# A change to a kernel

A Trainium2 kernel in raw Bass. Each change is traced through the code before it is run; then its result is given, and at the end why.

## The inputs

From the reference program:

~~~python
kernel_name = 'mk_audio_tower_d2_tok_audfeat768_r4_44afe1'
~~~

The reference program's inputs, by name, type and shape:

~~~text
x: float32 [64, 64, 192]
L0_tok_Wq: float32 [8, 16]
L0_tok_bq: float32 [8]
L0_tok_Wkv: float32 [16, 16]
L0_tok_bkv: float32 [8]
L0_attn_ln_w: float32 [192]
L0_attn_ln_b: float32 [192]
L0_attn_W_in: float32 [192, 1030]
L0_attn_conv_w: float32 [640, 1, 4]
L0_attn_conv_b: float32 [640]
L0_attn_A_log: float32 [6]
L0_attn_D: float32 [6]
L0_attn_dt_bias: float32 [6]
L0_attn_norm_w: float32 [384]
L0_attn_W_out: float32 [384, 192]
L0_ffn_w_fc: float32 [192, 6144]
L0_ffn_w_proj: float32 [6144, 192]
L0_ffn_w_gate: float32 [192, 8]
L1_attn_W_qkv: float32 [192, 576]
L1_attn_b_qkv: float32 [576]
L1_ffn_Wg: float32 [3, 192]
L1_ffn_W1: float32 [3, 192, 768]
L1_ffn_b1: float32 [3, 768]
L1_ffn_W2: float32 [3, 768, 192]
L1_ffn_b2: float32 [3, 192]
~~~

## The kernel

This version passes the check below. Parts that the changes do not touch are left out, as marked.

~~~python
from contextlib import ExitStack
import concourse.bass as bass
import numpy as np
from concourse import mybir
F32 = mybir.dt.float32
BF16 = mybir.dt.bfloat16
F32R = mybir.dt.float32r
I32 = mybir.dt.int32
U32 = mybir.dt.uint32
ALU = mybir.AluOpType
ACT = mybir.ActivationFunctionType
AX_X = mybir.AxisListType.X
P = 128
BLK = 32
D = 192
HD = 96
N_TOK = 2048
TILES = N_TOK // P
FR, FR2 = 16, 8
NH, HP = 6, 64
DI = NH * HP
DS = 128
CONV = DI + 2 * DS
KC = 4
NIN = 2 * DI + 2 * DS + NH
SB = 512
# ... lines 27 to 33 left out
def constant_table():
# ... lines 35 to 54 left out
    at, n = {}, 0
    for name, a in parts.items():
        at[name] = (n, a.shape[1])
        n += a.shape[1]
    return np.concatenate([a.astype(np.float32) for a in parts.values()], axis=1), at
PARAMS = [("bq", 1), ("bkv", 1), ("ln_w", 2), ("ln_b", 2), ("conv_w", 20), ("conv_b", 5), ("skip", 3), ("norm_w", 3),
          ("b_qk", 4), ("A_log", NH), ("dt_bias", NH), ("bq_row", P), ("b_v", D), ("wq", 64), ("wk", 64), ("wv", 64)]
def param_places():
    at, n = {}, 0
    for name, w in PARAMS:
        at[name] = (n, w)
        n += w
    return at, n
class Tile:
    def __init__(self, k, odd):
        self.k, self.odd, self.i = k, odd, k * 2 + odd
def pipelined(eng, n, stages, depth, straight=False, steps=2):
    first = depth + 1
    first += (n - first) % steps
    def step(t, turn=0):
        for lag, stage in stages:
            i = t - lag
            if 0 <= i and (i < n or not isinstance(turn, int)):
                stage(Tile(turn * (steps // 2) + i // 2, i % 2))
    if straight or first >= n:
        for t in range(n + depth - 1):
            step(t)
        return
    for t in range(first):
        step(t)
    with eng.Fori(0, (n - first) // steps) as turn:
        for t in range(first, first + steps):
            step(t, turn)
    for t in range(n, n + depth - 1):
        step(t)
def need(eng, sem, value):
    if not (isinstance(value, int) and value <= 0):
        eng.wait_ge(sem, value)
def need_alone(eng, m, *counts):
    counts = [(sem, value if isinstance(value, int) else eng.snap(value)) for sem, value in counts]
    if not all(isinstance(value, int) for _, value in counts):
        eng.wait_ge(m.loaded, 16)
    for sem, value in counts:
        need(eng, sem, value)
def after_first(eng, sem, turn, value):
    if not (isinstance(turn, int) and turn == 0):
        eng.wait_ge(sem, value)
def build(nc, dram):
    with ExitStack() as ctx:
        def sb(name, shape, dt=F32):
            return ctx.enter_context(nc.sbuf_tensor(name, shape, dt))
        m = Memory(nc, ctx, sb)
        ps = ctx.enter_context(nc.psum_tensor("psum", [P, 8, 512], F32))
        banks = [ps[:, n, :] for n in range(8)]
        with ExitStack() as early:
            s = SsmMemory(nc, early)
            with ExitStack() as inputs:
                s.hold_inputs(inputs)
                merge_frames(nc, dram, m, s, banks)
                project_in(nc, dram, m, s, banks)
# ... lines 115 to 117 left out
        with ExitStack() as late:
            w = ExpertMemory(nc, late)
            w.load(nc, dram)
            with ExitStack() as first:
                w.hold_first(nc, first)
                dispatch(nc, m, banks, 1, E1, 2 * TILES, m.pick[:, :], m.slot1, m.expert1, m.token1, T1, w)
# ... lines 124 to 127 left out
            choose_one(nc, m, banks)
            dispatch(nc, m, banks, 2, E2, TILES, m.pick2[:, :], None, m.expert2, m.token2, T2, None, m.score2, m.score_slot, m.out_row)
            experts(nc, m, ps, 2, E2, T2, m.expert2, m.token2, dram["x2"], dram["out"], [w.w1_high, w.w1_low], w.w2, w.b2, ACT.Gelu,
                    (w.w2_loaded, 32), (dram["h4"], m.score_slot, m.out_row))
class Memory:
    def __init__(self, nc, ctx, sb):
        table, at = constant_table()
# ... lines 135 to 137 left out
        self.n_early = sum(at["after"][:1])
        self.c = {n: self.const[:, a:a + w] for n, (a, w) in at.items()}
        self.p = {n: self.param[:, a:a + w] for n, (a, w) in places.items()}
        self.h = sb("h", [P, TILES, D])
        self.dt = sb("dt", [P, TILES * NH])
        self.dt_a = sb("dt_a", [P, TILES * NH])
# ... lines 144 to 146 left out
        self.w_gate = sb("w_gate", [HD, 2, E1])
        self.w_fc_low = sb("w_fc_low", [HD, E1 * 2 * HID], F32R)
        self.w_fc = self.w_fc_low[:, :].bitcast(F32)
        self.w_qkv = sb("w_qkv", [HD, 2, 3 * D])
        self.wg = sb("wg", [HD, 2, E2])
# ... lines 152 to 163 left out
        self.w_in_loaded = ctx.enter_context(nc.semaphore("w_in_loaded"))
# ... lines 165 to 170 left out
class ExpertMemory:
    def __init__(self, nc, ctx):
        self.w_proj = ctx.enter_context(nc.sbuf_tensor("w_proj", [P, E1 * HC * D], F32))
        self.w1_low = ctx.enter_context(nc.sbuf_tensor("w1_low", [HD + 1, E2 * 2 * HID], F32R))
# ... lines 175 to 184 left out
    def hold_first(self, nc, ctx):
        self.w_fc_high = ctx.enter_context(nc.sbuf_tensor("w_fc_high", [HD, E1 * 2 * HID], F32R))
    def hold_second(self, nc, ctx):
        self.w1_high = ctx.enter_context(nc.sbuf_tensor("w1_high", [HD + 1, E2 * 2 * HID], F32R))
        self.w2 = ctx.enter_context(nc.sbuf_tensor("w2", [P, E2 * HC * D], F32))
        self.b2 = ctx.enter_context(nc.sbuf_tensor("b2", [1, E2 * D], F32))
class SsmMemory:
    def __init__(self, nc, ctx):
        def sb(name, shape):
            return ctx.enter_context(nc.sbuf_tensor(name, shape, F32))
        self.nc, self.semaphores = nc, []
        self.xbc = sb("xbc", [P, 5, N_TOK])
        self.sz = sb("sz", [P, 3, N_TOK])
# ... lines 198 to 205 stand in the diff
def merge_frames(nc, dram, m, s, banks):
    with ExitStack() as ctx:
        def sb(name, shape, dt=F32):
            return ctx.enter_context(nc.sbuf_tensor(name, shape, dt))
        def sem(name):
            return s.semaphore(name)
        c, p = m.c, m.p
        G = 64
        x = s.sz[:, :, :].rearrange("p c t -> p (c t)").rearrange("p (i h d) -> p i h d", i=TILES, h=2)
        w_qk = sb("w_qk", [P, 2, G])
        wq_sc = sb("wq_scaled", [P, G])
# ... lines 217 to 232 stand in the diff
        w_in = s.xbc[0:HD, :, :].rearrange("p c t -> p (c t)")[:, 0:2 * NIN].rearrange("p (c n) -> p c n", c=2)
        st = sb("bn_sums", [P, 2, 6])
# ... lines 235 to 258 stand in the diff
            @block.sync
            def _(sp):
                sp.dma_start(m.const[:, 0:m.n_early], dram["const"][:, 0:m.n_early]).then_inc(early, 16)
                for i in range(TILES):
                    sp.dma_start(x[:, i, :, :], x_rows[i:i + 1, :, :, :].rearrange("a p h d -> (a p) h d")).then_inc(x_in[i], 16)
                sp.dma_start(m.const[:, m.n_early:], dram["const"][:, m.n_early:]).then_inc(m.loaded, 16)
                sp.dma_start(m.w_fc, dram["w_fc"]).then_inc(m.w_fc_loaded, 16)
                sp.dma_start(m.w_qkv[:, :, :], dram["w_qkv"].rearrange("(c p) n -> p c n", p=HD)).then_inc(m.w_qkv_loaded, 16)
                sp.dma_start(m.wg[:, :, :], dram["wg"].rearrange("(c p) e -> p c e", p=HD)).then_inc(m.wg_loaded, 16)
            @block.tensor
# ... lines 269 to 277 stand in the diff
                    for ch in range(3):
                        for half in range(2):
                            last = nc.tensor.matmul(ps_qk[t.odd][half * G:half * G + G, ch, :], x[:, t.i, half, ch * G:(ch + 1) * G],
                                                    w_qk[:, :, :].rearrange("p w n -> p (w n)"), start=True, stop=True)
                    last.then_inc(qk_mm, 1)
                def score(t):
                    pe.wait_ge(qk_ev, t.i + 1)
                    need(pe, s_min, t.i)
                    for ch in range(3):
                        for half in range(2):
                            at = slice(half * G, half * G + G)
                            last = nc.tensor.matmul(ps_s[at, :], qk[at, t.odd, ch, 0:G], qk[at, t.odd, ch, G:2 * G], start=ch == 0, stop=ch == 2)
                    last.then_inc(s_mm, 1)
                def turn_probs(t):
                    if t.i == 0:
                        pe.wait_ge(wv_ev, 1)
                    pe.wait_ge(p_norm, t.i + 1)
# ... lines 295 to 305 stand in the diff
                    for half in range(2):
                        last = nc.tensor.matmul(ps_o[half * G:half * G + G, :], ct[:, t.odd, half * G:half * G + G], x[:, t.i, half, :], start=True, stop=True)
# ... lines 308 to 326 stand in the diff
                act.dma_start(w_in, dram["w_in"].rearrange("(c p) n -> p c n", p=HD)).then_inc(m.w_in_loaded, 16)
                act.dma_start(m.w_out[:, :, :], dram["w_out"].rearrange("(c p) n -> p c n", p=P)).then_inc(m.w_out_loaded, 16)
                act.dma_start(m.w_gate[:, :, :], dram["w_gate"].rearrange("(c p) e -> p c e", p=HD)).then_inc(m.w_gate_loaded, 16)
                act.wait_ge(early, 16)
                act.activation(hb[:, 0:1], c["ones"][:, 0:1], ACT.Exp)
                act.wait_ge(params, 16)
                act.wait_ge(wv_mm, 1)
                act.activation(wv_t[:, :], ps_wv, ACT.Identity).then_inc(wv_ev, 1)
                def exponent(t):
                    act.wait_ge(s_min, t.i + 1)
                    need(act, p_norm, t.i - 1)
                    act.activation(pr[:, t.odd, :], s_m[:, t.odd, :], ACT.Exp, bias=least[:, t.odd:t.odd + 1], scale=-1.0,
                                   accum_out=rs[:, t.odd, 0:1]).then_inc(p_exp, 1)
                def take_probs(t):
                    act.wait_ge(pt_mm, t.i + 1)
                    need(act, c_mm, t.i - 1)
                    act.activation(pt[:, t.odd, :], ps_pt, ACT.Identity).then_inc(pt_ev, 1)
                def take_h(t):
# ... lines 345 to 363 stand in the diff
                dve.wait_ge(params, 16)
                sel = c["frame_sel"]
# ... lines 366 to 380 stand in the diff
                    nc.vector.tensor_tensor(qk[:, t.odd, :, :], ps_qk[t.odd], b_qk[:, :, :].rearrange("p w n -> p (w n)").unsqueeze(1).to_broadcast([P, 3, 2 * G]),
                                            ALU.add).then_inc(qk_ev, 1)
                def bar_and_least(t):
                    dve.wait_ge(s_mm, t.i + 1)
                    need(dve, p_exp, t.i - 1)
                    nc.vector.tensor_tensor_reduce(s_m[:, t.odd, :], ps_s, c["group_bar"], 1.0, 3e38, ALU.add, ALU.min,
                                                   least[:, t.odd:t.odd + 1]).then_inc(s_min, 1)
                def invert(t):
                    dve.wait_ge(p_exp, t.i + 1)
                    nc.vector.reciprocal(rs[:, t.odd, 1:2], rs[:, t.odd, 0:1]).then_inc(r_inv, 1)
                def normalise(t):
                    dve.wait_ge(r_inv, t.i + 1)
# ... lines 393 to 402 stand in the diff
                    nc.vector.tensor_tensor(ct[:, t.odd, :].rearrange("p (h n) -> p h n", h=2), ps_c.rearrange("p (h n) -> p h n", h=2),
                                            wq_sc[:, :].unsqueeze(1).to_broadcast([P, 2, G]), ALU.add).then_inc(c_ev, 1)
                def sum_rows(t):
                    dve.wait_ge(h_out, t.i + 1)
# ... lines 407 to 452 stand in the diff
            return ctx.enter_context(nc.sbuf_tensor(name, shape, dt))
        def sem(name):
            return s.semaphore(name)
        p = m.p
        n_dt = TILES * NH
        mag, ex, one_ex, ln1, back = (sb(n, [P, n_dt]) for n in ("dt_mag", "dt_exp", "dt_one_exp", "dt_log", "dt_back"))
        e_a = sb("exp_A", [P, NH])
        pre = sb("conv_out", [P, 5, SB])
        mag_done, exp_done, one_done, log_done, back1, back2, back3, sp_done, ea_done, a_done = (sem(n) for n in (
            "dt_mag_ready", "dt_exp_ready", "dt_one_exp_ready", "dt_log_ready", "dt_rounded", "dt_lost_ready",
            "dt_log_mended", "dt_softplus_ready", "exp_A_ready", "dt_A_ready"))
        proj, gate_out, tap3, taps, conv_silu = (sem(n) for n in ("projected", "gate_ready", "last_tap_done", "taps_done", "conv_ready"))
        chunks = [("conv", 0, 3), ("conv", 1, 4), ("gate", 0, 0), ("conv", 2, 5), ("conv", 3, 6), ("gate", 1, 1), ("conv", 4, 7), ("gate", 2, 2)]
        at = {(kind, c): n for n, (kind, c, _) in enumerate(chunks)}
        bank_of = {"conv": banks[0:5], "gate": banks[5:8]}
        with nc.Block() as block:
            @block.tensor
            def _(pe):
                def superblock(j):
                    for kind, c, ch in chunks:
                        if kind == "conv":
                            after_first(pe, taps, j, 3 * (5 * (j - 1) + c + 1))
                        else:
# ... lines 476 to 482 stand in the diff
                with pe.Fori(1, N_TOK // SB) as j:
                    superblock(j)
            @block.scalar
            def _(act):
                act.activation(e_a[:, :], p["A_log"], ACT.Exp).then_inc(ea_done, 1)
                act.wait_ge(mag_done, 1)
                act.activation(ex[:, :], mag[:, :], ACT.Exp, scale=-1.0).then_inc(exp_done, 1)
                act.wait_ge(one_done, 1)
                act.activation(ln1[:, :], one_ex[:, :], ACT.Ln).then_inc(log_done, 1)
# ... lines 492 to 494 left out
                def first_tap(j, c):
                    act.wait_ge(proj, 8 * j + at["conv", c] + 1)
                    after_first(act, conv_silu, j, 5 * (j - 1) + c + 1)
                    act.activation(pre[:, c, :], banks[c][:, :], ACT.Identity, bias=p["conv_b"][:, c:c + 1],
                                   scale=p["conv_w"][:, 4 * c + 3:4 * c + 4]).then_inc(tap3, 1)
                def silu(j, c):
                    act.wait_ge(taps, 3 * (5 * j + c + 1))
                    act.activation(s.xbc[:, c, bass.ds(j * SB, SB)], pre[:, c, :], ACT.Silu).then_inc(conv_silu, 1)
                def gate(j, c):
                    act.wait_ge(proj, 8 * j + at["gate", c] + 1)
                    act.activation(s.sz[:, c, bass.ds(j * SB, SB)], banks[5 + c][:, :], ACT.Silu).then_inc(gate_out, 1)
# ... lines 506 to 520 left out
                with act.Fori(1, N_TOK // SB) as j:
                    superblock(j)
            @block.vector
            def _(dve):
                nc.vector.scalar_tensor_tensor(mag[:, :], m.dt[:, :], -1.0, m.dt[:, :], ALU.mult, ALU.max).then_inc(mag_done, 1)
                dve.wait_ge(exp_done, 1)
                nc.vector.tensor_scalar(one_ex[:, :], ex[:, :], 1.0, None, ALU.add).then_inc(one_done, 1)
                dve.wait_ge(one_done, 1)
                nc.vector.tensor_scalar(back[:, :], one_ex[:, :], -1.0, None, ALU.add).then_inc(back1, 1)
                dve.wait_ge(back1, 1)
                nc.vector.tensor_tensor(mag[:, :], ex[:, :], back[:, :], ALU.subtract).then_inc(back2, 1)
                dve.wait_ge(back2, 1)
                dve.wait_ge(log_done, 1)
                nc.vector.tensor_tensor(one_ex[:, :], ln1[:, :], mag[:, :], ALU.add).then_inc(back3, 1)
                dve.wait_ge(back3, 1)
                nc.vector.scalar_tensor_tensor(m.dt[:, :], m.dt[:, :], 0.0, one_ex[:, :], ALU.max, ALU.add).then_inc(sp_done, 1)
                dve.wait_ge(sp_done, 1)
                dve.wait_ge(ea_done, 1)
                nc.vector.scalar_tensor_tensor(m.dt_a[:, :].rearrange("p (i h) -> p i h", h=NH), m.dt[:, :].rearrange("p (i h) -> p i h", h=NH), -1.0,
                                               e_a[:, :].unsqueeze(1).to_broadcast([P, TILES, NH]), ALU.mult, ALU.mult).then_inc(a_done, 1)
                def superblock(j):
                    for c in range(5):
                        full = pre[:, c, :].rearrange("p (b t) -> p b t", t=BLK)
                        src = banks[c][:, :].rearrange("p (b t) -> p b t", t=BLK)
                        for back_by in range(1, KC):
# ... lines 546 to 549 left out
                            nc.vector.scalar_tensor_tensor(full[:, :, back_by:], src[:, :, :BLK - back_by], p["conv_w"][:, 4 * c + 3 - back_by:4 * c + 4 - back_by],
                                                           full[:, :, back_by:], ALU.mult, ALU.add).then_inc(taps, 1)
                superblock(0)
                with dve.Fori(1, N_TOK // SB) as j:
                    superblock(j)
def state_space(nc, dram, m, s, ps):
    with ExitStack() as ctx:
        def sb(name, shape, dt=F32):
            return ctx.enter_context(nc.sbuf_tensor(name, shape, dt))
        def sem(name):
            return s.semaphore(name)
        c, p = m.c, m.p
        xb = sb("xbc_tile", [P, 2, 5, P])
        a_upto = sb("dt_a_upto", [P, 2, NH, BLK])
        ex = sb("decays", [P, 2, NH, BLK])
        gm = sb("bc_masked", [P, 2, P])
        mix = sb("mix", [P, 2, NH, 4, BLK])
# ... lines 567 to 573 left out
        mv = sb("bn_mean_var2", [P, 2, 2])
        xf = sb("xf_tile", [P, 2, D])
        xft = sb("xf_turned", [HD, 2, 2, P])
# ... lines 577 to 579 left out
        ps_d = ps[:, 0, 0:NH * BLK]
# ... lines 581 to 585 left out
        ps_u = ps[0:HD, 6, 0:256].rearrange("p (c t) -> p c t", c=2)
        ps_l = ps[:, 7, 0:E1]
        xb_in = [sem("xbc_in_even"), sem("xbc_in_odd")]
        (wo_ready, upto_done, d_mm, gx_mm, exp_done, g_done, x_done, mix_done, y_mm, xd_done, skip_done, gate_done, sq_done, sum2, sum3, q_mm, ms_done, rms_done,
         o_mm, h_done, sums, mean_var, eps_done, rstd_done, xf_done, u_mm, u_out, l_mm, l_out, top_done, ix_done, kept, picked) = (sem(n) for n in (
# ... lines 591 to 594 left out
        row_sent = [sem("xf_sent_even"), sem("xf_sent_odd")]
        def row(t, i):
            return t[:, bass.ds(i, 1), :].rearrange("p a d -> p (a d)")
        with nc.Block() as block:
            @block.sync
            def _(sp):
                def copy_tile(t):
                    need(sp, gx_mm, t.i - 1)
                    sp.dma_start(xb[:, t.odd, :, :], s.xbc[:, :, bass.ds(t.i * P, P)]).then_inc(xb_in[t.odd], 16)
                def store(t):
                    sp.wait_ge(xf_done, t.i + 1)
                    sp.dma_start(dram["x1"][bass.ds(t.i * P, P), :], xf[:, t.odd, :]).then_inc(row_sent[t.odd], 16)
                pipelined(sp, TILES, [(8, store), (0, copy_tile)], 12)
# ... lines 608 to 610 left out
            def _(pe):
# ... lines 612 to 616 left out
                    nc.tensor.matmul(ps_d, c["after"], a_upto[:, t.odd, :, :].rearrange("p h t -> p (h t)"), start=True, stop=True).then_inc(d_mm, 1)
# ... lines 618 to 622 left out
                        last = nc.tensor.transpose(ps_x[:, ch * P:(ch + 1) * P], xb[:, t.odd, ch, :], c["ident"])
# ... lines 624 to 639 left out
                def add_squares(t):
                    pe.wait_ge(sum3, t.i + 1)
                    nc.tensor.matmul(ps_q[t.odd], sqs[:, t.odd, 1, :], c["ones"][:, 0:1], start=True, stop=True).then_inc(q_mm, 1)
                def turn(t):
# ... lines 644 to 646 left out
                        last = nc.tensor.transpose(ps_u[:, ch, :], xf[:, t.odd, ch * HD:(ch + 1) * HD], c["ident"])
                    last.then_inc(u_mm, 1)
                def route(t):
                    pe.wait_ge(u_out, t.i + 1)
# ... lines 651 to 656 left out
            def _(act):
# ... lines 658 to 662 left out
                def skips(t):
                    need(act, gate_done, t.i - 1)
                    for ch in range(3):
                        act.activation(xd[:, t.odd, ch, :], s.xbc[:, ch:ch + 1, bass.ds(t.i * P, P)].rearrange("p a t -> p (a t)"), ACT.Identity,
                                       scale=p["skip"][:, ch:ch + 1]).then_inc(xd_done, 1)
# ... lines 668 to 671 left out
                def take_turned(t):
                    act.wait_ge(u_mm, t.i + 1)
                    need(act, l_mm, t.i - 1)
                    act.activation(xft[:, t.odd, :, :], ps_u, ACT.Identity).then_inc(u_out, 1)
                pipelined(act, TILES, [(2, decays), (5, squares), (9, take_turned), (3, skips)], 12)
            @block.vector
            def _(dve):
# ... lines 679 to 684 left out
                def times_dt(t):
                    need(dve, y_mm, t.i - 1)
                    nc.vector.tensor_tensor(xt[:, t.odd, :].rearrange("p (h c) -> p h c", h=NH), ps_x.rearrange("p (h c) -> p h c", h=NH),
                                            m.dt[:, bass.ds(t.i * NH, NH)].unsqueeze(2).to_broadcast([P, NH, HP]), ALU.mult).then_inc(x_done, 1)
                def mixing(t):
# ... lines 690 to 693 left out
                    nc.vector.tensor_tensor(mix[:, t.odd, :, :, :], ex[:, t.odd, :, :].unsqueeze(2).to_broadcast(wide),
                                            gm[:, t.odd, :].rearrange("p (b t) -> p b t", b=4).unsqueeze(1).to_broadcast(wide), ALU.mult).then_inc(mix_done, 1)
                def add_skip(t):
                    dve.wait_ge(y_mm, t.i + 1)
                    dve.wait_ge(xd_done, 3 * (t.i + 1))
                    nc.vector.tensor_tensor(xd[:, t.odd, :, :], xd[:, t.odd, :, :], ps_y[t.odd], ALU.add).then_inc(skip_done, 1)
                def gate(t):
# ... lines 701 to 703 left out
                    nc.vector.tensor_tensor(yg[:, t.odd, :, :], xd[:, t.odd, :, :], s.sz[:, :, bass.ds(t.i * P, P)], ALU.mult).then_inc(gate_done, 1)
                def mean_square(t):
                    dve.wait_ge(q_mm, t.i + 1)
                    need(dve, rms_done, t.i - 1)
                    nc.vector.tensor_scalar(col[:, t.odd, 0:1], ps_q[t.odd], 1.0 / DI, EPS, ALU.mult, ALU.add).then_inc(ms_done, 1)
                def residual(t):
                    dve.wait_ge(rms_done, t.i + 1)
                    need(dve, xf_done, t.i - 1)
                    nc.vector.scalar_tensor_tensor(row(m.h, t.i), ps_o[t.odd], col[:, t.odd, 1:2], row(m.h, t.i), ALU.mult, ALU.add).then_inc(h_done, 1)
                def sum_rows(t):
                    need_alone(dve, m, (h_done, t.i + 1))
                    nc.vector.bn_stats(st[:, t.odd, :], row(m.h, t.i)).then_inc(sums, 1)
                def moments(t):
                    need_alone(dve, m, (sums, t.i + 1))
                    nc.vector.bn_aggr(mv[:, t.odd, :], st[:, t.odd, :]).then_inc(mean_var, 1)
                def norm(t):
                    dve.wait_ge(rstd_done, t.i + 1)
                    need(dve, u_mm, t.i - 1)
                    need(dve, row_sent[t.odd], 16 * t.k)
                    nc.vector.tensor_scalar(xf[:, t.odd, :], row(m.h, t.i), mv[:, t.odd, 0:1], col[:, t.odd, 3:4], ALU.subtract, ALU.mult).then_inc(xf_done, 1)
# ... lines 724 to 735 left out
                def keep_top(t):
                    nc.vector.tensor_copy(m.top[:, bass.ds(t.i * 2, 2)], top[:, t.odd, 0:2]).then_inc(kept, 1)
                def keep_index(t):
                    dve.wait_ge(ix_done, t.i + 1)
                    nc.vector.tensor_copy(m.pick[:, bass.ds(t.i * 2, 2)], ix[:, t.odd, 0:2]).then_inc(picked, 1)
# ... lines 741 to 743 left out
            def _(pool):
                def spread(t):
                    need(pool, d_mm, t.i - 1)
                    nc.gpsimd.tensor_tensor(a_upto[:, t.odd, :, :], c["upto"].unsqueeze(1).to_broadcast([P, NH, BLK]),
                                            m.dt_a[:, bass.ds(t.i * NH, NH)].unsqueeze(2).to_broadcast([P, NH, BLK]), ALU.mult).then_inc(upto_done, 1)
# ... lines 749 to 752 left out
                def root_of_variance(t):
                    pool.wait_ge(mean_var, t.i + 1)
                    need(pool, xf_done, t.i - 1)
                    nc.gpsimd.tensor_tensor(col[:, t.odd, 2:3], mv[:, t.odd, 1:2], c["eps"], ALU.add).then_inc(eps_done, 1)
                    pool.wait_ge(eps_done, t.i + 1)
                    nc.gpsimd.tensor_tensor(col[:, t.odd, 3:4], col[:, t.odd, 2:3], c["minus_half"], ALU.pow).then_inc(rstd_done, 1)
                def sum_squares(t):
                    pool.wait_ge(sq_done, t.i + 1)
                    need(pool, q_mm, t.i - 1)
                    nc.gpsimd.tensor_tensor(sqs[:, t.odd, 0, :], sq[:, t.odd, 0, :], sq[:, t.odd, 1, :], ALU.add).then_inc(sum2, 1)
                    pool.wait_ge(sum2, t.i + 1)
                    nc.gpsimd.tensor_tensor(sqs[:, t.odd, 1, :], sqs[:, t.odd, 0, :], sq[:, t.odd, 2, :], ALU.add).then_inc(sum3, 1)
                pipelined(pool, TILES, [(0, spread), (5, sum_squares), (6, root_of_mean_square), (7, root_of_variance)], 12)
def dispatch(nc, m, banks, tag, n_exp, cols, pick, slot, tile_expert, tile_token, n_tiles, first=None, score=None, score_slot=None,
             out_row=None):
    with ExitStack() as ctx:
        def sb(name, shape, dt=F32):
            return ctx.enter_context(nc.sbuf_tensor(f"{name}_{tag}", shape, dt))
        def sem(name):
            return ctx.enter_context(nc.semaphore(f"{name}_{tag}"))
# ... lines 773 to 777 left out
        ones = sb("scan_ones", [P, n_exp * (cols + 1)])
# ... lines 779 to 792 left out
        parted, marked = sem("score_parted"), sem("scores_marked")
# ... lines 794 to 796 left out
        high_ready = sem("w_fc_high_ready")
# ... lines 798 to 803 left out
        picked, counted, step, gate_exp, in_tile_set, row_id_set, tile_id_set, in_row_set, tokens_mm = (sem(n) for n in (
# ... lines 805 to 808 left out
        with nc.Block() as block:
            @block.tensor
            def _(pe):
                pe.wait_ge(picked, 1)
                nc.tensor.matmul(ps_before, c["before"], one_hot[:, :, :].rearrange(flat), start=True, stop=True)
                nc.tensor.matmul(ps_count, c["ones"], one_hot[:, :, :].rearrange(flat), start=True, stop=True).then_inc(counted, 1)
# ... lines 815 to 824 left out
            def _(act):
                def times_row():
                    act.wait_ge(in_tile_set, 1)
                    act.activation(tile_id[:, :, 0, :], in_tile[:, :, :], ACT.Identity, scale=c["row_index"]).then_inc(row_id_set, 1)
                if first:
# ... lines 830 to 832 left out
                    for e in range(E1):
                        if e == 6:
                            times_row()
                        act.activation(of_expert(first.w_fc_high, e), of_expert(m.w_fc, e), ACT.Identity).then_inc(high_ready, 1)
# ... lines 837 to 851 left out
            def _(dve):
                done = [0]
                def then(ins):
                    done[0] += 1
                    ins.then_inc(step, 1)
                    dve.wait_ge(step, done[0])
# ... lines 858 to 860 left out
                nc.vector.tensor_tensor(one_hot[:, :, :], pick.unsqueeze(1).to_broadcast([P, n_exp, cols]),
                                        c["iota"][:, 0:n_exp].unsqueeze(2).to_broadcast([P, n_exp, cols]), ALU.is_equal).then_inc(picked, 1)
                then(nc.vector.memset(ones[:, :], 1.0))
                if score is not None:
                    rest = score[:, :]
                    for n in range(3):
                        nc.vector.tensor_copy(score_part[:, n, :], rest).then_inc(parted, 1)
                        if n < 2:
                            dve.wait_ge(parted, 2 * n + 1)
                            nc.vector.tensor_tensor(score_rest[:, n, :], rest, score_part[:, n, :], ALU.subtract).then_inc(parted, 1)
# ... lines 871 to 892 left out
                nc.vector.tensor_tensor(in_tile[:, :, :], tile_row[:, 0, :].unsqueeze(2).to_broadcast([P, cols, n_tiles]),
                                        c["iota"][:, 0:n_tiles].unsqueeze(1).to_broadcast([P, cols, n_tiles]), ALU.is_equal).then_inc(in_tile_set, 1)
                def mark_rows(a):
                    nc.vector.tensor_tensor(in_row[:, a:a + chunk, :], tile_row[:, 1, a:a + chunk].unsqueeze(2).to_broadcast([P, chunk, P]),
                                            c["iota"].unsqueeze(1).to_broadcast([P, chunk, P]), ALU.is_equal).then_inc(in_row_set, 1)
# ... lines 898 to 900 left out
                nc.vector.tensor_tensor(tile_id[:, :, 1, :].rearrange("p (i k) t -> p i k t", k=per_token),
                                        in_tile[:, :, :].rearrange("p (i k) t -> p i k t", k=per_token),
                                        c["iota"][:, 0:TILES].unsqueeze(2).unsqueeze(3).to_broadcast([P, TILES, per_token, n_tiles]), ALU.mult).then_inc(tile_id_set, 1)
# ... lines 904 to 931 left out
def experts(nc, m, ps, tag, n_exp, n_tiles, tile_expert, tile_token, src, dst, w_up, w_down, b_down, gelu, down_loaded, merge=None):
    kx = w_up[0].shape[0]
    groups = [(ch, x_part, w_part) for x_part, w_part in ((1, 0), (0, 1), (0, 0)) for ch in range(2)]
    with ExitStack() as ctx:
        def sb(name, shape, dt=F32):
            return ctx.enter_context(nc.sbuf_tensor(f"{name}_{tag}", shape, dt))
        def sem(name):
            return ctx.enter_context(nc.semaphore(f"{name}_{tag}"))
# ... lines 940 to 945 left out
        x_in = [sem("rows_in_even"), sem("rows_in_odd")]
        y_sent = [sem("rows_sent_even"), sem("rows_sent_odd")]
        y_scaled = sem("rows_scaled")
# ... lines 949 to 951 left out
        x_mm, x_out, x_low, up_mm, act_done, t_mm, t_out, down_mm, y_out, ones_set = (sem(n) for n in (
# ... lines 953 to 961 left out
        with nc.Block() as block:
# ... lines 963 to 972 left out
            def _(pool):
                def gather(t):
                    need(pool, x_mm, t.i - 1)
                    nc.gpsimd.indirect_dma_start(out=x[:, t.odd, :], out_offset=None, in_=src,
                                                 in_offset=bass.IndirectOffsetOnAxis(ap=tile_token[:, t.i:t.i + 1], axis=0)).then_inc(x_in[t.odd], 16)
# ... lines 978 to 986 left out
            def _(pe):
# ... lines 988 to 994 left out
                        last = nc.tensor.transpose(ps_x[:, ch, :], x[:, t.odd, ch * HD:(ch + 1) * HD], c["ident"])
# ... lines 996 to 1010 left out
                def turn_hidden(t):
                    pe.wait_ge(act_done, t.i + 1)
                    need(pe, t_out, 2 * t.i)
                    for ch in range(HC):
                        half, at = ch // 3, ch % 3
                        last = nc.tensor.transpose(ps_t[ch // 4][:, (ch % 4) * P:(ch % 4 + 1) * P], hid[:, t.odd, half, at * P:(at + 1) * P], c["ident"])
# ... lines 1017 to 1025 left out
                        nc.tensor.matmul(ps_y, c["ones"][0:1, :], b_down[0:1, bass.ds(e * D, D)], start=True, stop=False)
# ... lines 1027 to 1067 left out
def linear_attention(nc, dram, m, weights, ps):
    with ExitStack() as ctx:
        def sb(name, shape, dt=F32):
            return ctx.enter_context(nc.sbuf_tensor(name, shape, dt))
        def sem(name):
            return ctx.enter_context(nc.semaphore(name))
# ... lines 1074 to 1077 left out
        mv = sb("bn_mean_var4", [P, 2, 2, 2])
# ... lines 1079 to 1099 left out
        with nc.Block() as block:
# ... lines 1101 to 1115 left out
            def _(pool):
# ... lines 1117 to 1121 left out
                def root(t, n, known, eps_done, done, used):
# ... lines 1123 to 1203 left out
            def _(pe):
# ... lines 1205 to 1210 left out
                        last = nc.tensor.transpose(ps_t[n][:, ch, :], xn[:, t.odd, n, ch * HD:(ch + 1) * HD], c["ident"])
# ... lines 1212 to 1216 left out
                def project(t):
# ... lines 1218 to 1227 left out
                def score(t):
# ... lines 1229 to 1233 left out
                def attend(t):
# ... lines 1235 to 1245 left out
def choose_one(nc, m, banks):
    with ExitStack() as ctx:
        def sb(name, shape, dt=F32):
            return ctx.enter_context(nc.sbuf_tensor(name, shape, dt))
# ... lines 1250 to 1256 left out
        with nc.Block() as block:
# ... lines 1258 to 1265 left out
            def _(dve):
                done = [0]
# ... lines 1268 to 1329 left out
~~~

## The check

Each version is built for the chip and then run in the instruction-level simulator with its race detector on. The run must end, and the outputs must be finite and agree with the reference within bounds. A version can fail by a data race, a semaphore race, a deadlock, NaN or inf, wrong values, a read of memory that it has not written, or a refusal by the build. The simulator fills memory that was never written with NaN and refuses most reads of bytes that still belong to an earlier tile. The race detector takes semaphore waits and drains, with what follows from them, as order. Queue order serves between TensorE's matmuls and transposes, except in the row-tile case below; on another engine it does not order a compute instruction's write after an earlier compute instruction's read, whatever the distance. It also counts as data races, when nothing orders them, two engines on one PSUM bank and 32-partition quadrant, reads included; two matmuls from different row tiles of one tiling mode into one bank and quadrant; and two Pool instructions in which different Q7 cores both read or both write the same 16 partitions, the cores being counted from each operand's start partition. A wait on an engine's compute instruction covers its earlier compute instructions. Most reads of SBUF or PSUM bytes last written under another tensor's name are refused, padding included.

## Change 1, to the kernel above

~~~diff
--- before.py
+++ after.py
@@ -198,8 +198,8 @@
     def hold_inputs(self, ctx):
         def sb(name, shape):
             return ctx.enter_context(self.nc.sbuf_tensor(name, shape, F32R))
-        self.w_parts = sb("w_in_parts", [HD, 2, 2, NIN - NH])
-        self.ut_parts = sb("ut_parts", [HD, 2, 2, N_TOK])
+        self.w_parts = sb("w_in_parts", [HD + 1, 2, 2, NIN - NH])
+        self.ut_parts = sb("ut_parts", [HD + 1, 2, 2, N_TOK])
     def semaphore(self, name):
         self.semaphores.append(self.nc.alloc_semaphore(name))
         return self.semaphores[-1]
@@ -217,16 +217,13 @@
         wv_sel = sb("wv_selected", [P, G])
         wv_t = sb("wv_turned", [G, P])
         b_qk = sb("bq_negated", [P, 2, G])
-        dbkv = sb("bkv_diagonal", [G, G])
         bq_sc = sb("bq_scaled", [P, 1])
-        b_row = sb("bias_rows", [P, G])
         qk = sb("qk", [P, 2, 3, 2 * G])
         s_m = sb("scores", [P, 2, G])
         least = sb("least_score", [P, 2])
         pr = sb("exp_scores", [P, 2, G])
         rs = sb("row_sum", [P, 2, 2])
         pn = sb("probs", [P, 2, G])
-        pb = sb("probs_times_bias", [P, G])
         hb = sb("h_bias", [P, 2])
         pt = sb("probs_t", [G, 2, P])
         ct = sb("frame_mix", [P, 2, P])
@@ -235,24 +232,29 @@
         mv = sb("bn_mean_var", [P, 2, 2])
         ve = sb("var_eps", [P, 2, 2])
         root = sb("roots", [P, 2, 2])
-        hs = sb("h_scale_shift", [P, 2, 2])
+        more = sb("one_more", [P, 2])
+        shift = sb("minus_mean_times_roots", [P, 2, 2])
+        w_dt = sb("w_dt", [HD, 2, NH])
+        dt_b = sb("dt_bias_all", [P, NH])
         u = sb("normed_twice", [P, 2, D])
         ut = sb("ut_tile", [HD, 2, 2, P])
         ps_qk = [banks[o][:, 0:6 * G].rearrange("p (c n) -> p c n", c=3) for o in range(2)]
+        ps_hb, ps_row, ps_dtb = banks[4][:, P:P + 1], banks[7][0:HD + 1, :], banks[6][:, 0:NH]
         ps_s, ps_pt, ps_c, ps_o = banks[2][:, 0:G], banks[3][0:G, 0:P], banks[4][:, 0:P], banks[5][:, 0:D]
         ps_u = banks[6][0:HD, 0:256].rearrange("p (c t) -> p c t", c=2)
         ps_dt = banks[7][:, 0:NH]
-        ps_wv, ps_brow = banks[3][0:G, 0:P], banks[4][:, 0:G]
+        ps_wv = banks[3][0:G, 0:P]
         x_in = [sem(f"x_in_{i}") for i in range(TILES)]
         early, params = sem("early_constants_loaded"), sem("params_loaded")
-        w_ready, diag_ready, wv_mm, wv_ev, b_ready = sem("frame_weights_ready"), sem("bkv_diagonal_ready"), sem("wv_turned_mm"), sem("wv_turned_out"), sem("bias_rows_ready")
+        w_ready, wv_mm, wv_ev, ones_set = sem("frame_weights_ready"), sem("wv_turned_mm"), sem("wv_turned_out"), sem("ones_row_set")
+        row_mm, row_high, row_low, dtb_mm, dt_ready = sem("bias_row_product"), sem("bias_row_high"), sem("bias_row_low"), sem("dt_bias_product"), sem("dt_weights_ready")
         bsc_ready = sem("bq_scaled_ready")
         qk_mm, s_mm, pt_mm, c_mm, o_mm, u_mm, dt_mm = (sem(n) for n in (
             "qk_product", "score_product", "probs_transposed", "frame_mix_product", "h_product", "u_transposed", "dt_product"))
         qk_ev, s_min, p_exp, r_inv, p_norm, b_done, pt_ev, c_ev = (sem(n) for n in (
             "qk_out", "least_score_ready", "exp_ready", "sum_inverted", "probs_ready", "h_bias_ready", "probs_t_out", "frame_mix_out"))
-        h_out, st1, mv1, ve1, roots_done, shift, scaled, u_out, ha = (sem(n) for n in (
-            "h_ready", "sums1", "mean_var1", "var_eps1", "roots_ready", "h_shift_ready", "h_scaled", "u_ready", "h_plus_a"))
+        h_out, st1, mv1, ve1, roots_done, shift_set, u_out, ha = (sem(n) for n in (
+            "h_ready", "sums1", "mean_var1", "var_eps1", "roots_ready", "shift_ready", "u_ready", "h_plus_a"))
         ut_ev, ut_kept, ut_low, dt_out, w_high = (sem(n) for n in ("ut_out", "ut_high_ready", "ut_low_ready", "dt_out", "w_in_high_ready"))
         x_rows = dram["x"].rearrange("(i h p) d -> i p h d", h=2, p=P)
         with nc.Block() as block:
@@ -269,9 +271,7 @@
             def _(pe):
                 pe.wait_ge(early, 16)
                 pe.wait_ge(w_ready, 3)
-                nc.tensor.transpose(ps_wv, wv_sel[:, :], c["ident"])
-                pe.wait_ge(diag_ready, 1)
-                nc.tensor.matmul(ps_brow, c["ones"][0:G, :], dbkv[:, :], start=True, stop=True).then_inc(wv_mm, 1)
+                nc.tensor.transpose(ps_wv, wv_sel[:, :], c["ident"]).then_inc(wv_mm, 1)
                 def project(t):
                     pe.wait_ge(x_in[t.i], 16)
                     need(pe, qk_ev, t.i - 1)
@@ -295,11 +295,23 @@
                     need(pe, pt_ev, t.i)
                     nc.tensor.transpose(ps_pt, pn[:, t.odd, :], c["ident"]).then_inc(pt_mm, 1)
                 def mix_frames(t):
-                    if t.i == 0:
-                        pe.wait_ge(b_ready, 1)
                     pe.wait_ge(pt_ev, t.i + 1)
                     need(pe, c_ev, t.i)
-                    nc.tensor.matmul(ps_c, wv_t[:, :], pt[:, t.odd, :], start=True, stop=True).then_inc(c_mm, 1)
+                    need(pe, b_done, t.i)
+                    nc.tensor.matmul(ps_c, wv_t[:, :], pt[:, t.odd, :], start=True, stop=True)
+                    nc.tensor.matmul(ps_hb, pt[:, t.odd, :], p["bkv"][0:G, :], start=True, stop=True).then_inc(c_mm, 1)
+                def bias_row(t):
+                    if t.i == 0:
+                        pe.wait_ge(m.w_in_loaded, 16)
+                        for ch in range(2):
+                            last = nc.tensor.matmul(ps_dtb, p["ln_b"][0:HD, ch:ch + 1].to_broadcast([HD, P]), w_in[:, ch, NIN - NH:NIN], start=ch == 0, stop=ch == 1)
+                        last.then_inc(dtb_mm, 1)
+                    if t.i < 2:
+                        need(pe, row_low, t.i)
+                        for ch in range(2):
+                            last = nc.tensor.matmul(ps_row, p["ln_b"][0:HD, ch:ch + 1].to_broadcast([HD, HD + 1]), w_in[:, ch, t.i * 512:(t.i + 1) * 512],
+                                                    start=ch == 0, stop=ch == 1)
+                        last.then_inc(row_mm, 1)
                 def attend(t):
                     pe.wait_ge(c_ev, t.i + 1)
                     need(pe, h_out, t.i)
@@ -308,19 +320,22 @@
                     last.then_inc(o_mm, 1)
                 def turn_u(t):
                     pe.wait_ge(u_out, t.i + 1)
-                    need(pe, ut_kept, 2 * t.i)
+                    need(pe, ut_low, t.i)
+                    need(pe, ut_ev, t.i)
+                    if t.i == 0:
+                        pe.wait_ge(dt_ready, 3)
                     for ch in range(2):
                         last = nc.tensor.transpose(ps_u[:, ch, :], u[:, t.odd, ch * HD:(ch + 1) * HD], c["ident"])
                     last.then_inc(u_mm, 1)
                 def steps(t):
                     if t.i == 0:
-                        pe.wait_ge(m.w_in_loaded, 16)
-                    pe.wait_ge(ut_ev, 2 * (t.i + 1))
+                        pe.wait_ge(row_low, 2)
+                    pe.wait_ge(ut_ev, t.i + 1)
                     need(pe, dt_out, t.i)
                     for ch in range(2):
-                        last = nc.tensor.matmul(ps_dt, ut[:, t.odd, ch, :], w_in[:, ch, NIN - NH:NIN], start=ch == 0, stop=ch == 1)
+                        last = nc.tensor.matmul(ps_dt, ut[:, t.odd, ch, :], w_dt[:, ch, :], start=ch == 0, stop=ch == 1)
                     last.then_inc(dt_mm, 1)
-                pipelined(pe, TILES, [(3, mix_frames), (6, turn_u), (7, steps), (1, score), (0, project), (2, turn_probs), (3, attend)], 8, straight=True)
+                pipelined(pe, TILES, [(3, mix_frames), (6, turn_u), (7, steps), (1, score), (0, project), (2, turn_probs), (3, attend), (4, bias_row)], 8, straight=True)
             @block.scalar
             def _(act):
                 act.dma_start(m.param[:, :], dram["param"]).then_inc(params, 16)
@@ -345,19 +360,29 @@
                     act.wait_ge(o_mm, t.i + 1)
                     act.wait_ge(b_done, t.i + 1)
                     act.activation(m.h[:, t.i, :], ps_o, ACT.Identity, bias=hb[:, t.odd:t.odd + 1]).then_inc(h_out, 1)
+                def norm(t):
+                    act.wait_ge(shift_set, 2 * (t.i + 1))
+                    need(act, u_mm, t.i - 1)
+                    act.activation(u[:, t.odd, :], m.h[:, t.i, :], ACT.Identity, bias=shift[:, t.odd, 1:2], scale=root[:, t.odd, 1:2]).then_inc(u_out, 1)
+                def add_normed(t):
+                    act.wait_ge(u_out, t.i + 1)
+                    act.activation(m.h[:, t.i, :], m.h[:, t.i, :], ACT.Identity, bias=shift[:, t.odd, 0:1], scale=more[:, t.odd:t.odd + 1]).then_inc(ha, 1)
                 def take_u(t):
                     act.wait_ge(u_mm, t.i + 1)
+                    act.activation(s.ut_parts[0:HD, 0, :, t.i * P:(t.i + 1) * P], ps_u, ACT.Identity).then_inc(ut_kept, 1)
                     need(act, dt_mm, t.i - 1)
-                    need(act, ut_low, t.i - 1)
-                    for to, done in ((ut[:, t.odd, :, :], ut_ev), (s.ut_parts[:, 0, :, t.i * P:(t.i + 1) * P], ut_kept)):
-                        for ch in range(2):
-                            act.activation(to[:, ch, :], ps_u[:, ch, :], ACT.Identity, bias=p["ln_b"][0:HD, ch:ch + 1],
-                                           scale=p["ln_w"][0:HD, ch:ch + 1]).then_inc(done, 1)
+                    act.activation(ut[:, t.odd, :, :], ps_u, ACT.Identity).then_inc(ut_ev, 1)
                 def w_in_high(t):
-                    if t.i == 2:
+                    if t.i == 0:
                         act.wait_ge(m.w_in_loaded, 16)
-                        act.activation(s.w_parts[:, 0, :, :], w_in[:, :, 0:NIN - NH], ACT.Identity).then_inc(w_high, 1)
-                pipelined(act, TILES, [(6, take_u), (1, exponent), (2, take_probs), (3, take_h), (7, w_in_high)], 8, straight=True)
+                    if t.i < 4:
+                        ch, at = t.i // 2, slice(t.i % 2 * 512, t.i % 2 * 512 + 512)
+                        act.activation(s.w_parts[0:HD, 0, ch, at], w_in[:, ch, at], ACT.Identity, scale=p["ln_w"][0:HD, ch:ch + 1]).then_inc(w_high, 1)
+                def row_high_part(t):
+                    if t.i < 2:
+                        act.wait_ge(row_mm, t.i + 1)
+                        act.activation(s.w_parts[HD:HD + 1, 0, 0, t.i * 512:(t.i + 1) * 512], ps_row[HD:HD + 1, :], ACT.Identity).then_inc(row_high, 1)
+                pipelined(act, TILES, [(5, norm), (5, add_normed), (6, take_u), (1, exponent), (2, take_probs), (3, take_h), (2, w_in_high), (4, row_high_part)], 8, straight=True)
             @block.vector
             def _(dve):
                 dve.wait_ge(early, 16)
@@ -366,15 +391,11 @@
                 nc.vector.scalar_tensor_tensor(w_qk[:, 0, :], p["wq"], -SC, sel, ALU.mult, ALU.mult).then_inc(w_ready, 1)
                 nc.vector.tensor_tensor(w_qk[:, 1, :], p["wk"], sel, ALU.mult).then_inc(w_ready, 1)
                 nc.vector.tensor_tensor(wv_sel[:, :], p["wv"], sel, ALU.mult).then_inc(w_ready, 1)
-                nc.vector.tensor_scalar(dbkv[:, :], c["ident"][0:G, 0:G], p["bkv"][0:G, :], None, ALU.mult).then_inc(diag_ready, 1)
                 nc.vector.tensor_scalar(b_qk[:, 0, :], p["bq_row"][:, 0:G], -SC, None, ALU.mult).then_inc(bsc_ready, 1)
                 nc.vector.memset(b_qk[:, 1, :], 0.0).then_inc(bsc_ready, 1)
                 nc.vector.scalar_tensor_tensor(wq_sc[:, :], p["wq"], SC, sel, ALU.mult, ALU.mult)
                 nc.vector.tensor_scalar(bq_sc[:, :], p["bq"], SC, None, ALU.mult).then_inc(bsc_ready, 1)
                 dve.wait_ge(bsc_ready, 3)
-                dve.wait_ge(wv_mm, 1)
-                nc.vector.tensor_scalar(b_row[:, :], ps_brow, bq_sc[:, 0:1], None, ALU.add).then_inc(b_ready, 1)
-                dve.wait_ge(b_ready, 1)
                 def take_qk(t):
                     dve.wait_ge(qk_mm, t.i + 1)
                     need(dve, s_mm, t.i - 1)
@@ -393,10 +414,9 @@
                     need(dve, pt_mm, t.i - 1)
                     nc.vector.tensor_scalar(pn[:, t.odd, :], pr[:, t.odd, :], rs[:, t.odd, 1:2], None, ALU.mult).then_inc(p_norm, 1)
                 def bias_of_h(t):
-                    dve.wait_ge(p_norm, t.i + 1)
-                    need(dve, b_done, t.i)
+                    dve.wait_ge(c_mm, t.i + 1)
                     need(dve, h_out, t.i - 1)
-                    nc.vector.tensor_tensor_reduce(pb[:, :], pn[:, t.odd, :], b_row[:, :], 1.0, 0.0, ALU.mult, ALU.add, hb[:, t.odd:t.odd + 1]).then_inc(b_done, 1)
+                    nc.vector.tensor_tensor(hb[:, t.odd:t.odd + 1], ps_hb, bq_sc[:, :], ALU.add).then_inc(b_done, 1)
                 def take_mix(t):
                     dve.wait_ge(c_mm, t.i + 1)
                     need(dve, o_mm, t.i - 1)
@@ -407,46 +427,53 @@
                     nc.vector.bn_stats(st[:, t.odd, :], m.h[:, t.i, :]).then_inc(st1, 1)
                 def moments(t):
                     dve.wait_ge(st1, t.i + 1)
-                    need(dve, u_out, t.i - 1)
-                    need(dve, shift, 2 * (t.i - 1))
+                    need(dve, shift_set, 2 * (t.i - 1))
                     nc.vector.bn_aggr(mv[:, t.odd, :], st[:, t.odd, :]).then_inc(mv1, 1)
-                def norm(t):
-                    dve.wait_ge(roots_done, t.i + 1)
-                    need(dve, u_mm, t.i - 1)
-                    nc.vector.tensor_scalar(u[:, t.odd, :], m.h[:, t.i, :], mv[:, t.odd, 0:1], root[:, t.odd, 1:2], ALU.subtract, ALU.mult).then_inc(u_out, 1)
+                def low_part(t):
+                    dve.wait_ge(ut_kept, t.i + 1)
+                    at = slice(t.i * P, (t.i + 1) * P)
+                    nc.vector.tensor_tensor(s.ut_parts[0:HD, 1, :, at], ps_u, s.ut_parts[0:HD, 0, :, at], ALU.subtract).then_inc(ut_low, 1)
                 def take_dt(t):
                     dve.wait_ge(dt_mm, t.i + 1)
-                    nc.vector.tensor_tensor(m.dt[:, t.i * NH:(t.i + 1) * NH], ps_dt, p["dt_bias"], ALU.add).then_inc(dt_out, 1)
+                    nc.vector.tensor_tensor(m.dt[:, t.i * NH:(t.i + 1) * NH], ps_dt, dt_b[:, :], ALU.add).then_inc(dt_out, 1)
                 def w_in_low(t):
-                    if t.i == 3:
-                        dve.wait_ge(w_high, 1)
-                        nc.vector.tensor_tensor(s.w_parts[:, 1, :, :], w_in[:, :, 0:NIN - NH], s.w_parts[:, 0, :, :], ALU.subtract)
-                pipelined(dve, TILES, [(3, take_mix), (5, norm), (4, sum_rows), (1, bar_and_least), (4, moments), (0, take_qk), (1, invert), (7, take_dt),
-                                       (1, normalise), (1, bias_of_h), (7, w_in_low)], 8, straight=True)
+                    if t.i == 0:
+                        dve.wait_ge(m.w_in_loaded, 16)
+                        for ch in range(2):
+                            nc.vector.tensor_scalar(w_dt[:, ch, :], w_in[:, ch, NIN - NH:NIN], p["ln_w"][0:HD, ch:ch + 1], None, ALU.mult).then_inc(dt_ready, 1)
+                    if t.i < 4:
+                        ch, at = t.i // 2, slice(t.i % 2 * 512, t.i % 2 * 512 + 512)
+                        dve.wait_ge(w_high, t.i + 1)
+                        nc.vector.scalar_tensor_tensor(s.w_parts[0:HD, 1, ch, at], w_in[:, ch, at], p["ln_w"][0:HD, ch:ch + 1], s.w_parts[0:HD, 0, ch, at], ALU.mult, ALU.subtract)
+                def row_low_part(t):
+                    if t.i == 0:
+                        dve.wait_ge(dtb_mm, 1)
+                        nc.vector.tensor_tensor(dt_b[:, :], ps_dtb, p["dt_bias"], ALU.add).then_inc(dt_ready, 1)
+                    if t.i < 2:
+                        dve.wait_ge(row_high, t.i + 1)
+                        at = slice(t.i * 512, (t.i + 1) * 512)
+                        nc.vector.tensor_tensor(s.w_parts[HD:HD + 1, 1, 0, at], ps_row[HD:HD + 1, :], s.w_parts[HD:HD + 1, 0, 0, at], ALU.subtract).then_inc(row_low, 1)
+                pipelined(dve, TILES, [(3, take_mix), (3, bias_of_h), (4, sum_rows), (1, bar_and_least), (4, moments), (6, low_part), (7, take_dt), (0, take_qk), (1, invert),
+                                       (1, normalise), (3, w_in_low), (4, row_low_part)], 8, straight=True)
+                dve.wait_ge(ones_set, 1)
                 dve.wait_ge(m.loaded, 16)
             @block.gpsimd
             def _(pool):
+                nc.gpsimd.memset(s.ut_parts[HD:HD + 1, 0, 0, :].bitcast(F32), 1.0).then_inc(ones_set, 1)
+                pool.wait_ge(ones_set, 1)
                 pool.wait_ge(early, 16)
-                def low_part(t):
-                    pool.wait_ge(ut_kept, 2 * (t.i + 1))
-                    at = slice(t.i * P, (t.i + 1) * P)
-                    nc.gpsimd.tensor_tensor(s.ut_parts[:, 1, :, at], ut[:, t.odd, :, :], s.ut_parts[:, 0, :, at], ALU.subtract).then_inc(ut_low, 1)
                 def roots(t):
                     pool.wait_ge(mv1, t.i + 1)
                     need(pool, u_out, t.i - 1)
+                    need(pool, ha, t.i - 1)
                     nc.gpsimd.tensor_scalar(ve[:, t.odd, 0:1], mv[:, t.odd, 1:2], EPS, None, ALU.add).then_inc(ve1, 1)
                     nc.gpsimd.tensor_scalar(ve[:, t.odd, 1:2], mv[:, t.odd, 1:2], 1.0 + EPS, EPS * EPS, ALU.mult, ALU.add).then_inc(ve1, 1)
                     pool.wait_ge(ve1, 2 * (t.i + 1))
                     nc.gpsimd.tensor_tensor(root[:, t.odd, :], ve[:, t.odd, :], c["minus_half"].to_broadcast([P, 2]), ALU.pow).then_inc(roots_done, 1)
                     pool.wait_ge(roots_done, t.i + 1)
-                    need(pool, ha, t.i - 1)
-                    nc.gpsimd.tensor_scalar(hs[:, t.odd, 0:1], root[:, t.odd, 0:1], 1.0, None, ALU.add).then_inc(shift, 1)
-                    nc.gpsimd.tensor_scalar(hs[:, t.odd, 1:2], mv[:, t.odd, 0:1], root[:, t.odd, 0:1], None, ALU.mult).then_inc(shift, 1)
-                def add_normed(t):
-                    pool.wait_ge(u_out, t.i + 1)
-                    pool.wait_ge(shift, 2 * (t.i + 1))
-                    nc.gpsimd.tensor_scalar(m.h[:, t.i, :], m.h[:, t.i, :], hs[:, t.odd, 0:1], hs[:, t.odd, 1:2], ALU.mult, ALU.subtract).then_inc(ha, 1)
-                pipelined(pool, TILES, [(5, add_normed), (6, low_part), (4, roots)], 8, straight=True)
+                    nc.gpsimd.tensor_scalar(shift[:, t.odd, :], root[:, t.odd, :], mv[:, t.odd, 0:1], -1.0, ALU.mult, ALU.mult).then_inc(shift_set, 1)
+                    nc.gpsimd.tensor_scalar(more[:, t.odd:t.odd + 1], root[:, t.odd, 0:1], 1.0, None, ALU.add).then_inc(shift_set, 1)
+                pipelined(pool, TILES, [(4, roots)], 8, straight=True)
 def project_in(nc, dram, m, s, banks):
     with ExitStack() as ctx:
         def sb(name, shape, dt=F32):
@@ -476,7 +503,8 @@
                             after_first(pe, gate_out, j, 3 * (j - 1) + c + 1)
                         terms = [(half, w, u) for w, u in ((0, 1), (1, 0), (0, 0)) for half in range(2)]
                         for half, w, u in terms:
-                            last = nc.tensor.matmul(bank_of[kind][c][:, :], s.w_parts[:, w, half, ch * P:(ch + 1) * P], s.ut_parts[:, u, half, bass.ds(j * SB, SB)],
+                            k = HD + 1 if half == 0 and u == 0 else HD
+                            last = nc.tensor.matmul(bank_of[kind][c][:, :], s.w_parts[0:k, w, half, ch * P:(ch + 1) * P], s.ut_parts[0:k, u, half, bass.ds(j * SB, SB)],
                                                     start=(half, w, u) == terms[0], stop=(half, w, u) == terms[-1])
                         last.then_inc(proj, 1)
                 superblock(0)
~~~

### Trace

1. The hunks, in order.
- `hold_inputs`: `w_parts` and `ut_parts` grow from 96 to 97 partitions; bytes per partition are unchanged.
- SBUF: `dbkv`, `b_row`, `pb`, `hs` go; `more`, `shift`, `w_dt`, `dt_b` come.
- PSUM: new `ps_hb` (bank 4, column 128), `ps_row` (bank 7, partitions 0..96), `ps_dtb` (bank 6, columns 0..5).
- Semaphores: new `ones_set`, `row_mm`, `row_high`, `row_low`, `dtb_mm`, `dt_ready`, `shift_set`.
- PE: `mix_frames` gains a matmul into `ps_hb`; new `bias_row` (lag 4); new waits in `turn_u` and `steps`.
- ACT: takes over `norm` and `add_normed`; `take_u` becomes two copies; `w_in_high` in four pieces; new `row_high_part`.
- DVE: `bias_of_h` reads `ps_hb`; takes over `low_part`; new `w_dt`, `row_low_part`.
- Pool: a memset of ones on partition 96; `roots` writes `shift` and `more`.
- `project_in`: K is 97 when `half == 0 and u == 0`.

2. Schedule. With `straight=True, depth=8`, steps run t = 0..22 and a stage of lag L handles tile t−L. The largest lag is 7, so tile 15 is reached at step 22.

3. Bank 4. PE writes `ps_c` and `ps_hb` in `mix_frames(i)`; DVE alone reads them, in `take_mix(i)` and `bias_of_h(i)`, both behind `c_mm >= i+1`, which sits on the second matmul. The next write waits `need(pe, c_ev, t.i)` and `need(pe, b_done, t.i)`, so both readers of tile i−1 are done. The second `start=True` clears the written-bits and leaves the data, and `ps_c` is one closed matmul. Both matmuls have K=64 from partition 0, the same row tile. Cycle check: `bias_of_h(i)` needs `h_out >= i-1`, from ACT step i+1, which is earlier than DVE step i+3.

4. Bank 6, `ps_dtb` against `ps_u`. PE writes `ps_dtb` at step 4; DVE reads it in `row_low_part(0)` after `dtb_mm >= 1`. `dt_ready` counts two increments from `w_in_low(0)` (step 3) and one from this read (step 4), all on DVE. `turn_u(0)` at step 6 has `pe.wait_ge(dt_ready, 3)`, which closes the overwrite and also covers `w_dt` and `dt_b` for `steps` and `take_dt`.

5. Bank 6, readers of `ps_u`. These are now ACT twice in `take_u` and DVE once in `low_part`. For tile 0:
- PE step 6: two transposes, `u_mm` = 1.
- ACT step 6: `act.wait_ge(u_mm, t.i + 1)`, copy A into `ut_parts[0:HD, 0, ...]` from `ps_u`, `.then_inc(ut_kept, 1)`. Then `need(act, dt_mm, t.i - 1)`, skipped for value −1, and copy B, `act.activation(ut[:, t.odd, :, :], ps_u, ACT.Identity).then_inc(ut_ev, 1)`.
- DVE step 6: `dve.wait_ge(ut_kept, t.i + 1)`, then `tensor_tensor(s.ut_parts[0:HD, 1, :, at], ps_u, ...)`.

Is the DVE read ordered against copy B? `ut_kept` = 1 is raised by copy A, so it covers A and what came before it, and B is issued after it.

6. Other waits on DVE before `low_part(0)`. In step 6 the earlier stages are `take_mix(3)` and `bias_of_h(3)` (`c_mm >= 4`, `h_out >= 2`), `sum_rows(2)` (`h_out >= 3`), `bar_and_least(5)` (`s_mm >= 6`, `p_exp >= 4`) and `moments(2)`.
- `h_out` = 3 comes from `take_h(2)`, ACT step 5.
- `c_mm` = 4 needs `pt_ev >= 4`, from `take_probs(3)`, ACT step 5.
- `s_mm` = 6 comes from `score(5)` in PE step 6, which follows `mix_frames(3)` and `turn_u(0)`. `steps(0)`, the first waiter on `ut_ev`, is at PE step 7.
- `p_exp` = 4 is ACT step 4; `shift_set` comes from Pool's `roots(0)`.

None of these reaches ACT step 6, so DVE learns nothing about copy B.

7. The other direction. Copy B waits only on `dt_mm >= i-1`. For tiles 0 and 1 this is no wait. For tile 8 it is `dt_mm >= 7`, from `steps(6)` at PE step 13, whose knowledge of DVE includes `ut_low >= 7` from `turn_u(7)`, which is `low_part(6)`. `low_part(8)` is outside it. Tile 15 has the same shape: `dt_mm >= 14`, with `low_part(15)` at DVE step 21 unknown to ACT. ACT never waits on `ut_low` any more; `need(act, ut_low, t.i - 1)` was removed.

8. Finding. Copy B on ScalarE and `low_part` on VectorE both read bank 6, partitions 0..95 (quadrants 0, 1, 2), and `low_part` is released by the end of copy A. The Trainium skill, page "PSUM — Partial Sum Buffer", states that two different engines on one bank and quadrant collide even when both only read, and the check counts this as a race, reads included. The pair is unordered on every tile, first at step 6. Before the change only ACT read `ps_u`, and `low_part` read the SBUF tile `ut` on Pool. The write-after-read side is sound: `turn_u(i)` waits `ut_low >= i` and `ut_ev >= i`.

9. Bank 7, `ps_row` against `ps_dt`. `bias_row(0)` raises `row_mm` to 1; ACT reads partition 96, `row_high` = 1; DVE reads after `row_high >= 1`, `row_low` = 1; `bias_row(1)` has `need(pe, row_low, t.i)`. Here ACT reads once per trip, so the chain is complete. `steps(0)` waits `row_low >= 2` before it writes `ps_dt`. Columns: NIN = 768+256+6 = 1030, NIN−NH = 1024 = 2×512, matching the slices.

10. Row 96 written before read. K=97 terms are (half 0, w=1, u=0) and (half 0, w=0, u=0). They read `w_parts[96, 1, 0, :]` and `w_parts[96, 0, 0, :]`, both written for columns 0..1023, and `ut_parts[96, 0, 0, :]`, set by the memset. Rows 96 with half 1 or u=1 stay unwritten and unread. Partition 96 is a quadrant start.

11. `norm`, `add_normed`, `roots`. `norm(i)` waits `shift_set >= 2(i+1)`; `add_normed(i)` waits `u_out >= i+1` before overwriting `m.h`, and DVE's `bn_stats` read is ordered through `st1`, `mv1`, `shift_set`. `roots(i)` waits `u_out` and `ha >= i-1` before reusing its slot. Values: u = h·r1 − mean·r1 and h·(1+r0) − mean·r0, as before; `ln_w` and `ln_b` are folded into `w_parts`, `w_dt`, `dt_b` and row 96.

12. Operand legality. New at build time are the step-0 `to_broadcast` stationary operands in `bias_row`, the Pool memset through `.bitcast(F32)` of an F32R tensor later read by a matmul, and DVE writes into F32R. The Trainium skill does not say whether the builder refuses these, so they stay open. `low_part` and `row_low_part` take one PSUM input each.

13. Weighing. The unordered ACT and DVE reads of bank 6 follow from printed lines and hold on every schedule, from tile 0 at step 6. A refusal at build for the operands of step 12 would come earlier, but nothing printed establishes it. No wait cycle turned up. The forecast is a data race: a PSUM bank conflict on `ps_u` between copy B of `take_u` and `low_part`.

Verdict before the run: it fails with a data race (chance of passing: 4 in 100).

### Result

The version failed with a data race.

~~~text
PsumBankConflict: PSUM bank conflict (core 0): DVE READ(psum) and the earlier Activation READ(psum) both use PSUM bank 6, partitions 0-31, and nothing orders them: the earlier instruction is Activation instruction #30 and engine DVE is only synchronized with Activation instructions through #29.
Prior Instruction I-733 : ACT Activation out=[dt.float32@ut_tile_set:[[512, 96], [1, 256]]] in=[dt.float32@psum_set+3072:[[4096, 96], [1, 256]], 0, 1, 0] func=ActivationFunctionType.Identity  update:S[ut_out]++1
Current Instruction I-1087 : DVE TensorTensor wait:S[ut_high_ready]>=1 out=[dt.float32r@ut_parts_set+4096:[[8192, 96], [2048, 2], [1, 128]]] in=[dt.float32@psum_set+3072:[[4096, 96], [1, 256]], dt.float32r@ut_parts_set:[[8192, 96], [2048, 2], [1, 128]]] op=AluOpType.subtract  update:S[ut_low_ready]++1
~~~

## Trying a fix

Steps 5 to 8 of the trace found this fault. Prior I-733 is copy B of `take_u`, raising `ut_out`; current I-1087 is `low_part`, waiting `ut_high_ready` >= 1, which is copy A. Activation instruction #30 is thus one past the #29 that DVE knows, on bank 6.

~~~diff
--- before.py
+++ after.py
@@ -432,4 +432,5 @@
                 def low_part(t):
                     dve.wait_ge(ut_kept, t.i + 1)
+                    dve.wait_ge(ut_ev, t.i + 1)
                     at = slice(t.i * P, (t.i + 1) * P)
                     nc.vector.tensor_tensor(s.ut_parts[0:HD, 1, :, at], ps_u, s.ut_parts[0:HD, 0, :, at], ALU.subtract).then_inc(ut_low, 1)
~~~

Waiting for `ut_ev` >= i+1 puts `low_part(i)` behind both Activation reads; `turn_u(i+1)` already waits for `ut_low`, so copy A of the next tile follows. The new wait closes no cycle: copy B(i) needs `dt_mm` >= i-1 from PE step i+5, whose DVE needs end by step i+5. Bank 7 shows no such gap, since its second reader follows the only ACT read. A hidden second fault or wrong values remain the risk, weighed as small. Chance of passing: 87 in 100.

The patched version passed the check.

The run confirms that the added `ut_ev` wait orders `low_part` after both reads of `ps_u`, and it shows no second fault; the patched version was not run on a chip. The patch cures the fault. The kept `ut_kept` wait is now implied. Given up is `low_part` starting before copy B, which itself waits on `dt_mm`. Another place to mend is the order of the two copies in `take_u`.

## Why change 1 failed

The rule, from the check and from the Trainium skill's "PSUM — Partial Sum Buffer": two engines may not use one bank and quadrant at once, reads included. In the original kernel only ScalarE read `ps_u`; `low_part` ran on Pool from the SBUF tile `ut`.

A chip would be harmed where the reads overlap: that page reports error 1004 and wrong read data for a ScalarE read with a VectorE read. Overlap is possible here, since for tile 0 no wait stands between the two copies and `low_part` waits only for the first (not run on a chip).

The trace in hindsight. Step 5 decided it: `ut_kept` covers the first copy and not the second. Step 8 named the pair that the message reports.

Step 6 has one false clause: "`steps(0)`, the first waiter on `ut_ev`". The first is `turn_u(1)`, with `need(pe, ut_ev, t.i)` at value 1, which stands ahead of `steps(0)` in PE step 7. The conclusion holds, because that wait also comes after `score(5)` in step 6.

Step 12 is false in listing DVE writes into F32R as new: the original `w_in_low` already wrote `s.w_parts[:, 1, :, :]`, an F32R tensor, on VectorE. The doubts of step 12 are settled for the build: the failing version was built, and the patched version keeps the broadcast operands, the bitcast memset and the F32R writes. No second fault was named.

To carry over. When a change puts a second engine on a PSUM bank and quadrant, to read or to write, check that each of its accesses there is ordered before or after every access of the first engine, reads included. A semaphore raised by one access does not cover a later one.
